# A change to a kernel

A Trainium2 kernel in raw Bass. Each change is traced through the code before it is run; then its result is given, and at the end why.

## The inputs

From the reference program:

~~~python
kernel_name = 'mk_prb_d1_jaxref_r8_8197c9'
_drawn_inputs = setup_inputs
def setup_inputs(seed: int=0):
    np.random.seed(seed)
    _w = jnp.asarray
    def _L0_attn_setup():
        import jax, jax.numpy as jnp
        import numpy as np
        D_MODEL = 256
        H = 16
        D_K = D_MODEL // H
        key = jax.random.key(seed)
        ks = jax.random.split(key, 9)
        b, n, d = (2, 256, D_MODEL)
        s = 1.0 / np.sqrt(d)
        return {'x': jax.random.normal(ks[0], (b, n, d), jnp.float32), 'Wq': jax.random.normal(ks[1], (d, d), jnp.float32) * s, 'bq': jax.random.normal(ks[2], (d,), jnp.float32) * 0.01, 'Wk': jax.random.normal(ks[3], (d, d), jnp.float32) * s, 'bk': jax.random.normal(ks[4], (d,), jnp.float32) * 0.01, 'Wv': jax.random.normal(ks[5], (d, d), jnp.float32) * s, 'bv': jax.random.normal(ks[6], (d,), jnp.float32) * 0.01, 'Wo': jax.random.normal(ks[7], (d, d), jnp.float32) * s, 'bo': jax.random.normal(ks[8], (d,), jnp.float32) * 0.01}
    _L0_attn_in = _L0_attn_setup()
    def _L0_ffn_setup():
        import jax, jax.numpy as jnp
        import numpy as np
        H = 256
        E = 16
        K = 4
        I = 176
        IS = 176 * 2
        B, S = (1, 128)
        key = jax.random.key(seed)
        ks = jax.random.split(key, 9)
        scale = 0.02
        return {'hidden_states': jax.random.normal(ks[0], (B, S, H), dtype=jnp.float32), 'gate_w': jax.random.normal(ks[1], (E, H), dtype=jnp.float32) * scale, 'w_gate': jax.random.normal(ks[2], (E, H, I), dtype=jnp.float32) * scale, 'w_up': jax.random.normal(ks[3], (E, H, I), dtype=jnp.float32) * scale, 'w_down': jax.random.normal(ks[4], (E, I, H), dtype=jnp.float32) * scale, 'sw_gate': jax.random.normal(ks[5], (H, IS), dtype=jnp.float32) * scale, 'sw_up': jax.random.normal(ks[6], (H, IS), dtype=jnp.float32) * scale, 'sw_down': jax.random.normal(ks[7], (IS, H), dtype=jnp.float32) * scale}
    _L0_ffn_in = _L0_ffn_setup()
    _d = {'L0_attn_x': _L0_attn_in['x'], 'L0_attn_Wq': _L0_attn_in['Wq'], 'L0_attn_bq': _L0_attn_in['bq'], 'L0_attn_Wk': _L0_attn_in['Wk'], 'L0_attn_bk': _L0_attn_in['bk'], 'L0_attn_Wv': _L0_attn_in['Wv'], 'L0_attn_bv': _L0_attn_in['bv'], 'L0_attn_Wo': _L0_attn_in['Wo'], 'L0_attn_bo': _L0_attn_in['bo'], 'L0_ffn_gate_w': _L0_ffn_in['gate_w'], 'L0_ffn_w_gate': _L0_ffn_in['w_gate'], 'L0_ffn_w_up': _L0_ffn_in['w_up'], 'L0_ffn_w_down': _L0_ffn_in['w_down'], 'L0_ffn_sw_gate': _L0_ffn_in['sw_gate'], 'L0_ffn_sw_up': _L0_ffn_in['sw_up'], 'L0_ffn_sw_down': _L0_ffn_in['sw_down']}
    _x0 = _d['L0_attn_x']
    _d['L0_attn_x'] = jax.random.normal(jax.random.fold_in(jax.random.key(seed), 1), (4, 1024, 256), dtype=_x0.dtype)
    del _x0
    return _d
def setup_inputs(seed=0):
    import zlib
    import numpy as np
    out = dict(_drawn_inputs(seed))
    spreads = {}
    factors = {'L0_attn_bq': 64.0,
     'L0_attn_bk': 64.0,
     'L0_attn_bv': 36.409,
     'L0_attn_bo': 39.848,
     'L0_ffn_gate_w': 8.0,
     'L0_ffn_w_gate': 8.0,
     'L0_ffn_w_up': 8.0,
     'L0_ffn_w_down': 7.998,
     'L0_ffn_sw_gate': 2.907,
     'L0_ffn_sw_up': 2.878,
     'L0_ffn_sw_down': 2.875,
     'L0_attn_Wq': 3.5,
     'L0_attn_Wk': 3.512,
     'L0_attn_Wv': 2.761}
    for name, (base, spread) in spreads.items():
        noise = np.random.default_rng([zlib.crc32(name.encode()), seed]).standard_normal(out[name].shape)
        drawn = base * np.exp(spread * noise) if base else spread * noise
        out[name] = jnp.asarray(drawn.astype(out[name].dtype))
    for name, factor in factors.items():
        out[name] = (out[name] * factor).astype(out[name].dtype)
    return out
~~~

## The kernel

This version passes the check below. Parts that the changes do not touch are left out, as marked.

~~~python
from contextlib import ExitStack
import concourse.bass as bass
from concourse import mybir
F32 = mybir.dt.float32
F16 = mybir.dt.float16
BF16 = mybir.dt.bfloat16
I32 = mybir.dt.int32
U32 = mybir.dt.uint32
ALU = mybir.AluOpType
ACT = mybir.ActivationFunctionType
AX = mybir.AxisListType
P = 128
XS = 64.0
WS = 256.0
HS = 8.0
# ... lines 16 to 20 left out
NB = 3
MASKED = -1e30
LN_EPS = 1e-5
def token_mixer_with_experts(nc, x, wq, bq, wk, bk, wv, bv, wo, bo,
                             gate_w, w_gate, w_up, w_down, sw_gate, sw_up, sw_down, out):
    B, N, D = x.shape
    T = B * N
    E, _, I = w_gate.shape
    SH = sw_gate.shape[1] // I
    EW = E + SH
    H, DK = 16, D // 16
    TOPK = 4
    HC = D // P
    IP = I // 2
    TT = T // P
    CH = 512
    NCH = T // CH
    TPC = CH // P
    HG = H // 4
    NG = B * HG
    KT = N // P
    QC = N // CH
    UT = T * TOPK // P + E
    RS = UT * P
    STK = TERMS * DK
    STM = STK + 2
# ... lines 47 to 58 left out
    with keep:
        def alloc(ctx):
            def sb(name, shape, dt=F32):
                return ctx.enter_context(nc.sbuf_tensor(name, shape, dt))
# ... lines 63 to 67 left out
        sb, _, sem = alloc(keep)
        ident16 = sb("ident16", [P, P], F16)
        idh = sb("idh", [P, 2, P], BF16)
        ident = sb("ident", [P, P])
# ... lines 72 to 74 left out
        maskq = sb("maskq", [P, 2, P], BF16)
        maskk = sb("maskk", [P, 2, P], BF16)
# ... lines 77 to 89 left out
        s.rsum_d, s.alloc, s.ident16, s.idh, s.ident, s.gu_w, s.dn_w, s.woP = rsum_d, alloc, ident16, idh, ident, gu_w, dn_w, woP
        s.maskq, s.maskk, s.logits, s.entry, s.slot_i, s.tile_e, s.B, s.N = maskq, maskk, logits, entry, slot_i, tile_e, B, N
        s.D, s.T, s.E, s.I, s.SH, s.EW, s.H, s.DK = D, T, E, I, SH, EW, H, DK
        s.TOPK, s.HC, s.IP, s.TT, s.CH, s.NCH, s.TPC, s.HG = TOPK, HC, IP, TT, CH, NCH, TPC, HG
        s.NG, s.KT, s.QC, s.UT, s.RS, s.STK, s.STM = NG, KT, QC, UT, RS, STK, STM
# ... lines 95 to 103 left out
def load_keys_and_queries(sp, s, g):
    b, hg, buf = g // s.HG, g % s.HG, g % NB
    for e in range(2):
        for dst, src, blocks in ((s.Ks, s.k_d, ((0, 0), (1, 1), (2, 0))), (s.Qs, s.q_d, ((0, 0), (1, 0), (2, 1)))):
            for n, a in blocks:
                r = 64 * e + n * s.DK
                sp.dma_start(dst[r:r + s.DK, buf].rearrange("r j t -> r (j t)"),
                             src[b, a, hg, e].rearrange("r j t -> r (j t)")).then_inc(s.qk_in[buf], 16)
QK_LOADS = 12
def load_values(sp, s, g):
    b, hg, buf = g // s.HG, g % s.HG, g % NB
    sp.dma_start(s.Vs[:, buf, 0:s.KT * s.VW], s.v_d[b, hg]).then_inc(s.v_in[buf], 16)
def prepare(nc, s):
    D, E, HC, H, DK, TT, TPC, CH, NCH = s.D, s.E, s.HC, s.H, s.DK, s.TT, s.TPC, s.CH, s.NCH
    I, IP, HG, SH = s.I, s.IP, s.HG, s.SH
# ... lines 119 to 121 left out
    with ExitStack() as ctx:
        sb, ps, sem = s.alloc(ctx)
# ... lines 124 to 178 left out
        def _(sp):
# ... lines 180 to 190 left out
            for hg in range(HG):
                for h in range(4):
                    r = (4 * hg + h) * DK
                    sp.dma_start(s.woP[32 * h:32 * h + DK, hg, :], s.wo[r:r + DK, :]).then_inc(wo_in, 16)
# ... lines 195 to 225 left out
        def _(pool):
            def load_x(p, src):
                pool.dma_start(X[:, p], src.rearrange("(j p) d -> p j d", p=P)).then_inc(x_in[p], 16)
            def load_expert(n, g, u, d):
                pool.dma_start(gu[:, n, :, 0, :], g.rearrange("(c p) i -> p c i", p=P)).then_inc(gu_in[n], 16)
                pool.dma_start(gu[:, n, :, 1, :], u.rearrange("(c p) i -> p c i", p=P)).then_inc(gu_in[n], 16)
                pool.dma_start(dn[:, n], d.rearrange("(c p) n -> p c n", p=IP)).then_inc(gu_in[n], 16)
# ... lines 233 to 249 left out
            for b in range(NB):
                pool.memset(s.Vs[:, b, s.KT * s.VW:], 0.0)
# ... lines 252 to 254 left out
            def halves(t, compare, fill, sign):
# ... lines 256 to 263 left out
            halves(s.idh, ALU.not_equal, 1.0, 1)
            halves(s.maskq, ALU.is_ge, MASKED, 1)
            halves(s.maskk, ALU.is_ge, MASKED, -1)
            def step(c, p, first, last):
# ... lines 268 to 270 left out
                for n in range(EPC):
                    e = c * EPC + n
                    pool.wait_ge(lo_made, 2 * (c * EPC + n + 1))
                    load_expert(n, *(w[bass.ds(e, 1)].rearrange("o r c -> (o r) c") for w in (s.w_gate, s.w_up, s.w_down)))
# ... lines 275 to 278 left out
        def expert_parts(c, n):
            e = slice(E + n, E + n + 1) if c is None else bass.ds(c * EPC + n, 1)
# ... lines 281 to 283 left out
        def _(act):
            def root(c):
                act.wait_ge(rv_done, c + 1)
                act.activation(rstd[:, :], rv[:, :], ACT.Sqrt, scale=XS * XS).then_inc(rstd_done, 1)
# ... lines 288 to 293 left out
            def columns(c, p):
                for j in range(TPC):
                    if j % 2 == 0:
                        act.wait_ge(turned, TPC * c + j + 2)
                    if j == 0 and not (isinstance(c, int) and c < 2):
                        act.wait_ge(xt_st, 16 * (c - 1))
                        act.wait_ge(v_done, 2 * (c - 1))
                    act.activation(XT[:, p, j].rearrange("p a c t -> p (a c t)"), tp[j // 2][:, j % 2],
                                   ACT.Copy).then_inc(xt_done, 1)
            def weights_high(c, n):
                (gh, _), (dh, _) = expert_parts(c, n)
                done = 0 if c is None else c + 1
                act.wait_ge(gu_in[n], 48 * (done + 1))
                act.activation(gh, gu[:, n], ACT.Copy, scale=WS).then_inc(hi_made, 1)
                act.activation(dh, dn[:, n], ACT.Copy, scale=WS).then_inc(hi_made, 1)
            def product(c, i):
# ... lines 310 to 313 left out
                act.activation(F[:, i % 2], qk[i % 2][:, :], ACT.Identity, scale=QS / (XS * WS), bias=bias)
                if not (isinstance(c, int) and c == 0):
                    act.wait_ge(qk_st[i], 16 * c)
                act.activation(F2[:, i, 0], qk[i % 2][:, :], ACT.Identity, scale=QS / (XS * WS),
                               bias=bias).then_inc(f1_done, 1)
            def step(c, p, first, last):
# ... lines 320 to 327 left out
                if more(p, last):
                    columns(c + 1, 1 - p)
                act.wait_ge(lg_done, c + 1)
                act.activation(s.logits[:, bass.ds(c * TPC, TPC), :], lg[:, :, :], ACT.Copy,
                               scale=1.0 / (XS * WS)).then_inc(lg_out, 1)
# ... lines 333 to 335 left out
            for i in range(2):
                for h in range(HC):
                    to = F[:, i, h * D:(h + 1) * D].rearrange("p (g e r j) -> p e g r j", g=HG, e=2, j=2)
                    of = w32[:, i, h].rearrange("p (g j e r) -> p e g r j", g=HG, e=2, j=2)
                    for e in range(2):
                        act.activation(to[:, e], of[:, e], ACT.Copy, scale=WS).then_inc(w_scaled, 1)
# ... lines 342 to 344 left out
            act.activation(w16[:, 2, 0], w32[:, 2], ACT.Copy, scale=WS).then_inc(w_hi, 1)
            act.wait_ge(gt_out, 1)
            act.activation(g16[:, 0], gT32[:, :, :], ACT.Copy, scale=WS).then_inc(w_hi, 1)
            act.wait_ge(b_scaled, 1)
            rows_high(0, 0)
            columns(0, 0)
            for n in range(SH):
# ... lines 352 to 354 left out
        def _(dve):
# ... lines 356 to 371 left out
            def normalise(c, p):
# ... lines 373 to 375 left out
                newton(c, 2, dve.tensor_scalar(nw[:, 2], nw[:, 1], -0.5 / (XS * XS), 1.5, ALU.mult, ALU.add))
# ... lines 377 to 389 left out
            def values(c, i):
# ... lines 391 to 393 left out
                for g in range(HG):
                    gc = slice(4 * g * DK, 4 * (g + 1) * DK)
                    dve.scalar_tensor_tensor(
                        out=Vg[:, g, 2 * i:2 * i + 2, :, 0:DK],
                        in0=vp[i][:, :, gc].rearrange("p j (h e) -> p j h e", h=4), scalar=1.0 / (XS * WS),
                        in1=bvb[:, gc].rearrange("p (j h e) -> p j h e", j=1, h=4).broadcast_to([P, 2, 4, DK]),
                        op0=ALU.mult, op1=ALU.add).then_inc(v_out, 1)
            def weights_low(c, n):
                (gh, gl), (dh, dl) = expert_parts(c, n)
                done = n if c is None else SH + c * EPC + n
                dve.wait_ge(hi_made, 2 * done + 1)
                dve.scalar_tensor_tensor(out=gl, in0=gu[:, n], scalar=WS, in1=gh,
                                         op0=ALU.mult, op1=ALU.subtract).then_inc(lo_made, 1)
                dve.wait_ge(hi_made, 2 * done + 2)
                dve.scalar_tensor_tensor(out=dl, in0=dn[:, n], scalar=WS, in1=dh,
                                         op0=ALU.mult, op1=ALU.subtract).then_inc(lo_made, 1)
            def step(c, p, first, last):
# ... lines 411 to 431 left out
            dve.scalar_tensor_tensor(out=w16[:, 2, 1], in0=w32[:, 2], scalar=WS, in1=w16[:, 2, 0],
                                     op0=ALU.mult, op1=ALU.subtract).then_inc(w_lo, 1)
            dve.wait_ge(w_hi, 4)
            dve.scalar_tensor_tensor(out=g16[:, 1], in0=gT32[:, :, :], scalar=WS, in1=g16[:, 0],
# ... lines 436 to 440 left out
            for n in range(SH):
# ... lines 442 to 444 left out
        def _(pe):
# ... lines 446 to 456 left out
            def step(c, p, first, last):
# ... lines 458 to 474 left out
                for j in range(TPC):
                    terms = [(a, b, h) for a in range(2) for b in range(2) for h in range(HC)]
                    for n, (a, b, h) in enumerate(terms):
# ... lines 478 to 493 left out
            for c in range(HC):
                last = pe.transpose(gt[:, c], g32[:, c * P:(c + 1) * P], s.ident[0:E, 0:E])
# ... lines 496 to 499 left out
def route(nc, s):
    TT, E, TOPK, UT, RS = s.TT, s.E, s.TOPK, s.UT, s.RS
    with ExitStack() as ctx:
        sb, ps, sem = s.alloc(ctx)
# ... lines 504 to 535 left out
        UC = (UT + P - 1) // P
# ... lines 537 to 552 left out
        def _(pool):
# ... lines 554 to 561 left out
            pool.iota(zslot[:, :, 0], [[0, UT]], base=s.T, channel_multiplier=1)
# ... lines 563 to 571 left out
        def _(sp):
# ... lines 573 to 576 left out
        def _(act):
# ... lines 578 to 580 left out
        def _(pe):
# ... lines 582 to 590 left out
        def _(dve):
# ... lines 592 to 612 left out
            then(dve.scalar_tensor_tensor(out=s.entry[:, :, :].bitcast(F32)[:, :, 1].rearrange("p (t k) -> p t k", k=TOPK),
                                          in0=top8[:, :, 0:TOPK], scalar=1.0 / (HS * WS),
# ... lines 615 to 649 left out
            then(dve.tensor_scalar(pt_f[:, :], pf, float(UT), None, ALU.mult))
            then(dve.scalar_tensor_tensor(out=slot_f[:, :], in0=hi_f[:, :], scalar=1.0 - P * UT, in1=pt_f[:, :],
# ... lines 652 to 654 left out
            dve.tensor_copy(s.tile_e[:, :], te_p[:, :, :].rearrange("p c t -> p (c t)")[:, 0:UT]).then_inc(routed, 1)
def attention_and_experts(nc, s):
    D, N, B, H, DK, HG, NG, KT, QC, CH, TT = s.D, s.N, s.B, s.H, s.DK, s.HG, s.NG, s.KT, s.QC, s.CH, s.TT
    STK, STM, VW = s.STK, s.STM, s.VW
    E, SH, I, IP, HC, UT, TOPK, T = s.E, s.SH, s.I, s.IP, s.HC, s.UT, s.TOPK, s.T
    Qs, Ks, Vs, qk_in, v_in = s.Qs, s.Ks, s.Vs, s.qk_in, s.v_in
    assert N == 2 * CH and HG == 4 and QC == 2
    with ExitStack() as ctx:
        sb, ps, sem = s.alloc(ctx)
        PB = 3
        probs = sb("probs", [P, PB, 4 * CH])
        part = sb("part", [P, 2, 2, 2, 2, KT])
        rmax = sb("rmax", [P, 2, 4 * KT])
        nm = sb("nm", [4 * KT, 2, 2, P], F16)
# ... lines 669 to 673 left out
        YA = sb("YA", [P, KT, D])
        slots = sb("slots", [P, UT, 2], I32)
        GB, AHEAD = 8, 6
        XG = sb("XG", [P, GB, 2, HC, P], F16)
        XC = sb("XC", [P, 2, 2, HC, P], F16)
# ... lines 679 to 685 stand in the diff
        smp = ps("smp", [P, 2, CH])
        stp = ps("stp", [P, 2, CH])
        pvp = ps("pvp", [P, CH])
# ... lines 689 to 695 stand in the diff
        wop = outs[:, 1]
        last_tiles = [smp[:, 0, 0:D], smp[:, 1, 0:D], stp[:, 0, 0:D], stp[:, 1, 0:D], gup[:, 0:D], turn[:, 0:D], yp,
                      pvp[:, 0:D]]
# ... lines 699 to 711 stand in the diff
                out += [(j, ((0, 0, P, 0), (2, 0, 3 * P, P))),
                        (j, ((1, 0, 2 * P, 0), (5, CH, 2 * P, 2 * P))),
                        (j, ((3, 0, CH, 0),)), (j, ((4, 0, CH, 0),)), (j, ((5, 0, CH, 0),)),
# ... lines 715 to 717 left out
        MAXP = max_pieces()
        MP = len(MAXP)
        STEPS = [(q, t, max(0, t * P - q * CH)) for q in range(QC) for t in range((q + 1) * CH // P)]
        NST = len(STEPS)
# ... lines 722 to 743 stand in the diff
        mT_done = sem("mT_done"); nm_a = sem("nm_a"); nm_done = sem("nm_done"); nm_in = sem("nm_in")
        st_done = sem("st_done"); exp_done = sem("exp_done"); pv_done = sem("pv_done"); oe_done = sem("oe_done")
        sums_in = sem("sums_in"); rec_done = sem("rec_done"); rec_st = sem("rec_st"); rb_in = sem("rb_in")
# ... lines 747 to 750 left out
        xp_done = sem("xp_done"); xc_done = sem("xc_done"); gu_done = sem("gu_done"); th_done = sem("th_done")
        sg_done = sem("sg_done"); hf_done = sem("hf_done"); hT_done = sem("hT_done"); hh_done = sem("hh_done"); hl_done = sem("hl_done")
        y_done = sem("y_done"); yo_done = sem("yo_done"); added = sem("added")
# ... lines 754 to 756 left out
        def _(pool):
# ... lines 758 to 760 left out
            pool.dma_start(s.out[T:T + P, :], YA[:, 0]).then_inc(added, 16)
# ... lines 762 to 772 left out
            def scatter_add(r):
                pool.wait_ge(yo_done, TT + r + 1)
                pool.wait_ge(added, 16 * adds_before(r))
                pool.indirect_dma_start(s.out, bass.IndirectOffsetOnAxis(ap=slots[:, r, 0:1], axis=0),
                                        Y[:, r % YB], None, compute_op=ALU.add).then_inc(added, 16)
            def add_attention(b, h, adds):
                t0 = h * KT // 2
                pool.wait_ge(ya_done, b * KT + t0 + KT // 2)
                pool.wait_ge(added, 16 * adds)
                row = (b * KT + t0) * P
                pool.dma_start(s.out[row:row + CH, :].rearrange("(t p) d -> p t d", p=P),
                               YA[:, t0:t0 + KT // 2], accum_op=ALU.add).then_inc(added, 16)
# ... lines 785 to 787 left out
                pool.wait_ge(out_st[i], 16 * TT // YB)
            for r in range(UT):
# ... lines 790 to 799 stand in the diff
        @block.sync
        def _(sp):
            def send_max(g):
                sp.wait_ge(nm_done, g + 1)
                for e in range(2):
                    for a in range(2):
                        row = 64 * e + STK + a
                        sp.dma_start(Qs[row:row + 1, g % NB].rearrange("o j (t q) -> o (j t) q", q=P),
                                     nm[2 * KT * e:2 * KT * (e + 1), g % 2, a, :]).then_inc(nm_in, 16)
# ... lines 809 to 821 left out
            def shared_columns(t):
                if t >= 2:
                    sp.wait_ge(gu_done, SH * (t - 1))
# ... lines 825 to 827 left out
                    sp.wait_ge(yo_done, t - 1)
                sp.dma_start(xs[:, t % 2], s.xf[t * P:(t + 1) * P, :]).then_inc(xs_in[t % 2], 16)
# ... lines 830 to 841 stand in the diff
            for t in range(2):
                shared_columns(t)
                shared_rows(t)
            send_max(0)
            for g in range(NG):
                for n in range(SLOTS):
                    if n == 0 and g + 2 < NG:
                        if g:
                            sp.wait_ge(st_done, SLOTS * g)
# ... lines 851 to 853 left out
                    if n == 1 and g + 2 < NG:
                        if g:
                            sp.wait_ge(pv_done, NST * g)
# ... lines 857 to 883 stand in the diff
                    for e in range(2):
                        rows = slice(64 * e, 64 * e + STK)
                        last = pe.matmul(banks[:, e, col:col + w], Qs[rows, buf, j, t * P:(t + 1) * P],
                                         Ks[rows, buf, j, k0:k0 + w], start=i == 0, stop=k0 + w <= t * P,
# ... lines 888 to 900 stand in the diff
                q, t, q0 = STEPS[st]
                w = CH - q0
# ... lines 903 to 905 left out
                if SLOTS * g + n:
                    pe.wait_ge(exp_done, SLOTS * g + n)
                diag = t * P >= q * CH
                for i, j in enumerate(pairs):
                    for e in range(2):
                        rows = slice(64 * e, 64 * e + STM)
                        last = pe.matmul(stp[:, e, i * w:(i + 1) * w], Ks[rows, buf, j, t * P:(t + 1) * P],
                                         Qs[rows, buf, j, q * CH + q0:(q + 1) * CH], start=i == 0, stop=not diag,
# ... lines 914 to 921 stand in the diff
                w = CH - q0
                buf = g % NB
                if st == 0:
# ... lines 925 to 927 left out
                pe.wait_ge(exp_done, SLOTS * g + LAST[st] + 1)
                for h in range(4):
                    o = t * VW + h * (DK + 1)
                    last = pe.matmul(pvp[32 * h:32 * h + 32, q0:CH], Vs[:, buf, o:o + 2 * DK],
                                     probs[:, st % PB, h * w:(h + 1) * w], start=t == 0,
                                     stop=t == (q + 1) * CH // P - 1, tile_position=(0, 32 * h))
                last.then_inc(pv_done, 1)
            def project_groups(bank, t, begin, end):
                for hg in range(begin, end):
                    last = pe.matmul(bank, OT[:, hg, t * P:(t + 1) * P], s.woP[:, hg, :],
                                     start=hg == 0, stop=hg == HG - 1)
                return last
            def project(b, t, youts):
                if t == 0:
                    pe.wait_ge(ot_done, QC * HG * (b + 1))
                if b * KT + t:
                    pe.wait_ge(ya_done, b * KT + t)
                pe.wait_ge(yo_done, youts)
                project_groups(wop, t, 0, HG).then_inc(wo_done, 1)
            def weights_of(t, e, *ix):
                if isinstance(e, int):
# ... lines 949 to 971 stand in the diff
                        pe.wait_ge(xc_in[x % 2], 16 * (x // 2 + 1))
                else:
                    x = v - SU
                    pe.wait_ge(xc_done, x + 1)
                e = expert_of(v)
                n = 0
                for a, b in PASSES:
                    for h in range(HC):
                        last = pe.matmul(gup[:, 0:2 * I], XC[:, x % 2, a, h], weights_of(s.gu_w, e, b, h, slice(0, 2 * I)),
                                         start=n == 0, stop=n == 5)
                        n += 1
                last.then_inc(gu_done, 1)
            def turn_h(v):
# ... lines 985 to 995 stand in the diff
                if begin and v:
                    pe.wait_ge(yo_done, v // SH if v < SU else TT + v - SU)
                if projected:
                    pe.wait_ge(ya_done, projected)
                e = expert_of(v)
                n = 0
                for c in range(2):
                    for a, b in PASSES:
                        last = pe.matmul(yp, h16[:, v % 2, a, c], weights_of(s.dn_w, e, b, c, slice(0, D)),
                                         start=begin and n == 0, stop=end and n == 5)
                        n += 1
                last.then_inc(y_done, 1)
                if v >= SU:
# ... lines 1009 to 1050 stand in the diff
            for t in range(KT):
                if over[t]:
                    pe.wait_ge(*over[t])
                project_groups(last_tiles[t], t, 0, HG - 1)
            for t in range(KT):
                if t % (KT // QC) == 0:
                    pe.wait_ge(ot_done, QC * (NG - 1) + t // (KT // QC) + 1)
                project_groups(last_tiles[t], t, HG - 1, HG).then_inc(wo_done, 1)
        @block.vector
        def _(dve):
            def reduce_piece(g, m, banks):
                j, blocks = MAXP[m]
                dve.wait_ge(smax_done, MP * g + m + 1)
                for t, k0, w, col in blocks:
                    last = dve.tensor_reduce(part[:, g % 2, k0 // CH, :, j, t], banks[:, :, col:col + w], AX.X, ALU.max)
                last.then_inc(red_done, 1)
            def close_max(g):
                p = g % 2
                dve.wait_ge(red_done, MP * (g + 1))
                dve.tensor_tensor(rmax[:, p, :], part[:, p, 0].rearrange("p e j t -> p (e j t)"),
                                  part[:, p, 1].rearrange("p e j t -> p (e j t)"), ALU.max).then_inc(rmax_done, 1)
            def send_to_rows(g):
                p = g % 2
                dve.wait_ge(mT_done, g + 1)
                dve.tensor_scalar(nm[:, p, 0], mxp, -1.0 / ONES, None, ALU.mult).then_inc(nm_a, 1)
                dve.wait_ge(nm_a, g + 1)
                dve.scalar_tensor_tensor(out=nm[:, p, 1], in0=mxp, scalar=-1.0 / ONES, in1=nm[:, p, 0], op0=ALU.mult,
                                         op1=ALU.subtract).then_inc(nm_done, 1)
# ... lines 1079 to 1088 left out
            def normalise(g):
                b, hg = g // HG, g % HG
                dve.wait_ge(rb_in, 64 * (g + 1))
                if hg == 0 and b:
                    dve.wait_ge(wo_done, KT * b)
                for q in range(QC):
                    dve.tensor_tensor(OT[:, hg, q * CH:(q + 1) * CH], rb[:, q], oe[:, q], ALU.mult).then_inc(ot_done, 1)
            def silu_times_up(v):
                dve.wait_ge(th_done, v + 1)
# ... lines 1098 to 1106 stand in the diff
                dve.tensor_tensor(h16[:, v % 2, 1].rearrange("i c t -> i (c t)"), hp,
                                  h16[:, v % 2, 0].rearrange("i c t -> i (c t)"), ALU.subtract).then_inc(hl_done, 1)
            def shared_out(t):
                dve.wait_ge(y_done, SH * (t + 1))
                dve.wait_ge(xs_in[t % 2], 16 * (t // 2 + 1))
                if t >= YB:
                    dve.wait_ge(out_st[t % YB], 16 * (t // YB))
                dve.scalar_tensor_tensor(out=Y[:, t % YB], in0=yp, scalar=1.0 / (HS * WS), in1=xs[:, t % 2],
                                         op0=ALU.mult, op1=ALU.add).then_inc(yo_done, 1)
# ... lines 1116 to 1152 stand in the diff
                        normalise(g - 1)
                    if n == OUT0:
                        out_chunk(g, 0)
# ... lines 1156 to 1166 stand in the diff
        @block.scalar
        def _(act):
            def exps(g, n):
                st, pairs = SCP[n]
                w = CH - STEPS[st][2]
                act.wait_ge(st_done, SLOTS * g + n + 1)
                if n != LAST[st] or len(pairs) == 2:
                    if NST * g + st >= PB:
                        act.wait_ge(pv_done, NST * g + st - PB + 1)
                if len(pairs) == 2:
                    to = probs[:, st % PB, 0:4 * w].rearrange("p (j e w) -> p e j w", j=2, e=2)
                    of = stp[:, :, 0:2 * w].rearrange("p e (j w) -> p e j w", j=2)
                else:
                    j = pairs[0]
                    to = probs[:, st % PB, 2 * j * w:(2 * j + 2) * w].rearrange("p (e w) -> p e w", e=2)
                    of = stp[:, :, 0:w]
                act.activation(to, of, ACT.Exp, scale=float(DK) ** -0.5 / QS ** 2).then_inc(exp_done, 1)
            def gates(v):
                act.wait_ge(gu_done, v + 1)
                if v:
                    act.wait_ge(sg_done, v)
                act.activation(th[:, :], gup[:, 0:I], ACT.Tanh, scale=0.5 / (XS * WS)).then_inc(th_done, 1)
            def high_part(v):
                act.wait_ge(hT_done, v + 1)
                if v >= 2:
                    act.wait_ge(y_done, v - 1)
                act.activation(h16[:, v % 2, 0].rearrange("i c t -> i (c t)"), hp, ACT.Copy).then_inc(hh_done, 1)
            def columns(r):
# ... lines 1195 to 1200 stand in the diff
                    act.wait_ge(sl_in, 16)
                if r < YB:
                    act.wait_ge(out_st[r], 16 * TT // YB)
                else:
                    act.wait_ge(added, 16 * (adds_before(r - YB) + 1))
                weight = slots[:, :, :].bitcast(F32)[:, r, 1:2]
# ... lines 1207 to 1224 stand in the diff
        "L0_ffn_sw_gate", "L0_ffn_sw_up", "L0_ffn_sw_down"]
def kernel(**inputs):
    import numpy as _np
# ... lines 1228 to 1242 left out
~~~

## The check

Each version is built for the chip and then run in the instruction-level simulator with its race detector on. The run must end, and the outputs must be finite and agree with the reference within bounds. A version can fail by a data race, a semaphore race, a deadlock, NaN or inf, wrong values, a read of memory that it has not written, or a refusal by the build. The simulator fills memory that was never written with NaN and refuses most reads of bytes that still belong to an earlier tile.

## Change 1, to the kernel above

~~~diff
--- before.py
+++ after.py
@@ -679,7 +679,8 @@
         xs = sb("xs", [P, 2, D])
         th = sb("th", [P, I])
         sg = sb("sg", [P, I])
-        hf = sb("hf", [P, 2, I])
+        FB = 3
+        hf = sb("hf", [P, FB, I])
         h16 = sb("h16", [IP, 2, 2, 2, P], F16)
         YB = 4
         Y = sb("Y", [P, YB, D])
@@ -689,7 +690,7 @@
         gup = ps("gup", [P, CH])
         turn = ps("turn", [P, CH])
         outs = ps("outs", [P, 2, D])
-        mxp = gup[0:4 * KT, 3 * P:4 * P]
+        mxp = smp[0:4 * KT, 0, 0:P]
         xp = turn[:, 0:2 * P].bitcast(F16)
         hp = turn[0:IP, 2 * P:4 * P]
         yp = outs[:, 0]
@@ -699,13 +700,8 @@
         SLOTS = 20
         SU = TT * SH
         NV = SU + UT
-        B0U = SU // HG
-        BU = UT // (NG - HG)
-        RT = HG * BU
-        MAX_SLOTS = [1, 2, 3, 4, 4, 5, 6, 7, 8, 9, 9, 10, 11, 12, 13, 14, 15, 16]
-        TURN, FINISH, RECIPS, OUT0 = 17, 6, 3, 6
-        PROJECT_AT = {(0, 9): 0, (0, 11): 1, (0, 13): 2, (0, 15): 3, (0, 17): 4, (0, 19): 5, (1, 1): 6, (1, 3): 7}
-        HALF_AFTER = (8, 13)
+        TURN, FINISH, RECIPS, OUT0 = 18, 6, 3, 6
+        PROJECT_FROM = 8
         def max_pieces():
             out = []
             for j in range(2):
@@ -722,22 +718,49 @@
         SCP = []
         for st, (_, _, q0) in enumerate(STEPS):
             SCP += [(st, (0, 1))] if CH - q0 <= CH // 2 else [(st, (0,)), (st, (1,))]
-        assert len(SCP) == SLOTS and MP == len(MAX_SLOTS) == 18
+        assert len(SCP) == SLOTS and MP == TURN
         LAST = [max(n for n, x in enumerate(SCP) if x[0] == st) for st in range(NST)]
         def values_at(n):
             return [st for st in range(NST) if LAST[st] + 1 == n]
-        AT_16 = [n for n in range(SLOTS) if n not in (4, 9, 14, TURN)]
-        AT_12 = [j * SLOTS // 12 for j in range(12)]
-        assert B0U == len(AT_16) and BU == len(AT_12) and TURN not in AT_12
-        def unit_at(g, n):
-            at = AT_16 if g < HG else AT_12
-            if n not in at:
-                return None
-            return (g * B0U if g < HG else SU + (g - HG) * BU) + at.index(n)
+        def project_at(g, n):
+            k = g % HG * SLOTS + n - PROJECT_FROM
+            return k // 2 if g >= HG and k >= 0 and k % 2 == 0 and k // 2 < KT else None
+        def fixed_work(g, n):
+            st, pairs = SCP[n]
+            w = CH - STEPS[st][2]
+            work = 100 + len(pairs) * (w * 5 // 12 + (100 if w < CH or STEPS[st][1] == 4 * STEPS[st][0] else 0))
+            work += 330 if n < TURN and g + 1 < NG else 0
+            work += sum(200 + w * 7 // 6 for w in (CH - STEPS[x][2] for x in values_at(n)))
+            return work + (1750 if project_at(g, n) is not None else 0)
+        def spread_units():
+            halves = []
+            for v in range(NV + LAG):
+                halves += [(0, v)] * (v < NV) + [(1, v - LAG)] * (v >= LAG)
+            cost = [(880 if v < SU else 1200, 980)[h] for h, v in halves]
+            every = [(g, n) for g in range(NG) for n in range(SLOTS)]
+            per_slot = (sum(cost) + sum(fixed_work(g, n) for g, n in every)) / (len(every) - SPARE)
+            first, second, i, used = {}, {}, 0, 0
+            for k, x in enumerate(every):
+                used += fixed_work(*x)
+                for _ in range(2):
+                    if i < len(halves) and used + cost[i] / 2 <= per_slot * (k + 1) and x not in (first, second)[halves[i][0]]:
+                        (first, second)[halves[i][0]][x] = halves[i][1]
+                        used += cost[i]
+                        i += 1
+            assert i == len(halves)
+            return first, second
+        LAG, SPARE = 2, 4
+        FIRST, SECOND = spread_units()
+        second_slot = {v: g * SLOTS + n for (g, n), v in SECOND.items()}
+        def half_after(b, h):
+            last = (b + 1) * HG * SLOTS + PROJECT_FROM + h * KT + KT - 2
+            return max(v - 1 - SU for v in range(SU + 1, NV) if second_slot[v] <= last)
+        HALF_AFTER = {half_after(b, h): (b, h) for b in range(B - 1) for h in range(2)}
+        assert len(HALF_AFTER) == 2 * (B - 1)
         def adds_before(r):
-            return 1 + r + sum(1 for b in range(1, B) for k in HALF_AFTER if (b - 1) * RT + k < r)
+            return 1 + r + sum(1 for k in HALF_AFTER if k < r)
         def adds_before_half(b, h):
-            return adds_before((b - 1) * RT + HALF_AFTER[h] + 1) - 1
+            return adds_before(half_after(b, h) + 1) - 1
         ALL_ADDS = adds_before(UT)
         a_const = sem("a_const")
         smax_done = sem("smax_done"); red_done = sem("red_done"); rmax_done = sem("rmax_done")
@@ -790,10 +813,9 @@
                 scatter_add(r)
                 if r + AHEAD < UT:
                     gather(r + AHEAD)
-                b, k = r // RT + 1, r % RT
-                if k in HALF_AFTER:
-                    h = HALF_AFTER.index(k)
-                    add_attention(b - 1, h, adds_before_half(b, h))
+                if r in HALF_AFTER:
+                    b, h = HALF_AFTER[r]
+                    add_attention(b, h, adds_before_half(b, h))
             for h in range(2):
                 add_attention(B - 1, h, ALL_ADDS)
             pool.wait_ge(added, 16 * (ALL_ADDS + 2))
@@ -830,12 +852,12 @@
             def store_shared(t):
                 sp.wait_ge(yo_done, t + 1)
                 sp.dma_start(s.out[t * P:(t + 1) * P, :], Y[:, t % YB]).then_inc(out_st[t % YB], 16)
-            def after_unit(v):
+            def after_first(v):
                 if v < SU and v % SH == SH - 1 and v // SH + 2 < TT:
                     shared_columns(v // SH + 2)
-                d = v - 2
-                if 0 <= d < SU and d % SH == SH - 1:
-                    t = d // SH
+            def after_second(v):
+                if 0 < v <= SU and (v - 1) % SH == SH - 1:
+                    t = (v - 1) // SH
                     store_shared(t)
                     if t + 2 < TT:
                         shared_rows(t + 2)
@@ -857,27 +879,32 @@
                         load_values(sp, s, g + 2)
                     if n == RECIPS + 1 and g:
                         spread_reciprocals(g - 1)
-                    if n == TURN + 1 and g + 1 < NG:
+                    if n == TURN and g + 1 < NG:
                         send_max(g + 1)
-                    v = unit_at(g, n)
-                    if v is not None:
-                        after_unit(v)
+                    if (g, n) in FIRST:
+                        after_first(FIRST[g, n])
+                    if (g, n) in SECOND:
+                        after_second(SECOND[g, n])
             send_sums(NG - 1)
             spread_reciprocals(NG - 1)
             for i in range(YB):
                 sp.wait_ge(out_st[i], 16 * TT // YB)
         @block.tensor
         def _(pe):
-            def masks(bank, e, col, mask):
-                for a in range(2):
-                    last = pe.matmul(bank[:, col:col + P], s.idh[64 * e:64 * e + 64, a], mask[64 * e:64 * e + 64, a],
-                                     start=False, stop=a == 1, tile_position=(64 * e, 0), skip_group_check=True)
+            def masks(banks, col, mask, halves):
+                for a, begin, end in halves:
+                    for e in range(2):
+                        rows = slice(64 * e, 64 * e + 64)
+                        last = pe.matmul(banks[:, e, col + begin:col + end], s.idh[rows, a], mask[rows, a, begin:end],
+                                         start=False, stop=True, tile_position=(64 * e, 0), skip_group_check=True)
                 return last
             def max_piece(g, m, banks, reduced):
                 j, blocks = MAXP[m]
                 buf = g % NB
                 if m == 0:
                     pe.wait_ge(qk_in[buf], 16 * QK_LOADS * (g // NB + 1))
+                    if g:
+                        pe.wait_ge(nm_done, g)
                 if reduced > 0:
                     pe.wait_ge(red_done, reduced)
                 for i, (t, k0, w, col) in enumerate(blocks):
@@ -888,13 +915,10 @@
                                          tile_position=(64 * e, 0), skip_group_check=True)
                 for t, k0, w, col in blocks:
                     if k0 + w == (t + 1) * P:
-                        for e in range(2):
-                            last = masks(banks[:, e], e, col + w - P, s.maskq)
+                        last = masks(banks, col + w - P, s.maskq, ((0, 0, P), (1, P // 2, P)))
                 last.then_inc(smax_done, 1)
-            def turn_max(g, units):
+            def turn_max(g):
                 pe.wait_ge(rmax_done, g + 1)
-                if units:
-                    pe.wait_ge(hf_done, units)
                 pe.transpose(mxp, rmax[:, g % 2, :], s.ident[:, :]).then_inc(mT_done, 1)
             def score_piece(g, n):
                 st, pairs = SCP[n]
@@ -914,8 +938,7 @@
                                          tile_position=(64 * e, 0), skip_group_check=True)
                 if diag:
                     for i, j in enumerate(pairs):
-                        for e in range(2):
-                            last = masks(stp[:, e], e, i * w, s.maskk)
+                        last = masks(stp, i * w, s.maskk, ((1, 0, P), (0, 0, P // 2)))
                 last.then_inc(st_done, 1)
             def values(g, st):
                 q, t, q0 = STEPS[st]
@@ -949,23 +972,26 @@
                     return t[(slice(None), e) + ix]
                 return t[(slice(None), bass.ds(e, 1)) + ix].rearrange("p o i -> p (o i)")
             experts = {}
+            turned_rows, turned_h = [0], [0]
             def turn_rows(r):
                 q = r % GB
                 pe.wait_ge(xg_in[q], 16 * (r // GB + 1))
-                pe.wait_ge(hl_done, SU + r - 2)
+                pe.wait_ge(hl_done, turned_h[0])
+                if turned_rows[0]:
+                    pe.wait_ge(xc_done, turned_rows[0])
                 for a in range(2):
                     for h in range(HC):
                         o = (a * HC + h) * P
                         last = pe.transpose(xp[:, o:o + P], XG[:, q, a, h], s.ident16[:, :])
                 last.then_inc(xp_done, 1)
+                turned_rows[0] += 1
+            def load_expert(r):
                 experts[r] = pe.value_load(s.tile_e[0:1, r:r + 1], min_val=0, max_val=E - 1)
             def expert_of(v):
                 return E + v % SH if v < SU else experts[v - SU]
-            def gate_up(v, maxima):
+            def gate_up(v):
                 if v:
                     pe.wait_ge(hf_done, v)
-                if maxima:
-                    pe.wait_ge(nm_done, maxima)
                 if v < SU:
                     x = v // SH
                     if v % SH == 0:
@@ -985,11 +1011,12 @@
                 pe.wait_ge(hf_done, v + 1)
                 if v:
                     pe.wait_ge(hl_done, v)
-                if v + 2 >= SU and v + 2 < NV:
-                    pe.wait_ge(xc_done, v + 2 - SU + 1)
+                if turned_rows[0]:
+                    pe.wait_ge(xc_done, turned_rows[0])
                 for c in range(2):
-                    last = pe.transpose(hp[:, c * P:(c + 1) * P], hf[:, v % 2, c * IP:(c + 1) * IP], s.ident[:, :])
+                    last = pe.transpose(hp[:, c * P:(c + 1) * P], hf[:, v % FB, c * IP:(c + 1) * IP], s.ident[:, :])
                 last.then_inc(hT_done, 1)
+                turned_h[0] += 1
             def down(v, projected):
                 begin, end = (v % SH == 0, v % SH == SH - 1) if v < SU else (True, True)
                 pe.wait_ge(hl_done, v + 1)
@@ -1009,42 +1036,43 @@
                     del experts[v - SU]
             for m in range(MP):
                 max_piece(0, m, (smp, stp)[m % 2], m - 1)
-            turn_max(0, 0)
+            turn_max(0)
             pe.wait_ge(red_done, MP)
             projected = 0
             youts = 0
             for g in range(NG):
-                b, hg = g // HG, g % HG
                 for n in range(SLOTS):
-                    pieces = [m for m in range(MP) if MAX_SLOTS[m] == n and g + 1 < NG]
-                    if pieces:
-                        max_piece(g + 1, pieces[0], smp, MP * (g + 1) + pieces[0])
+                    a, z = FIRST.get((g, n)), SECOND.get((g, n))
+                    def second_half():
+                        turn_h(z)
+                        if z:
+                            down(z - 1, projected)
+                        return z // SH if z <= SU else TT + z - SU
+                    if a is not None and z is not None:
+                        youts = second_half()
+                    if n < TURN and g + 1 < NG:
+                        max_piece(g + 1, n, smp, MP * (g + 1) + n)
                     score_piece(g, n)
-                    v = unit_at(g, n)
-                    if v is not None:
-                        if SU <= v + 1 < NV:
-                            turn_rows(v + 1 - SU)
-                        gate_up(v, min(g + 2, NG) if n > TURN else g + 1)
-                        if v >= 2:
-                            down(v - 2, projected if b else 0)
-                            youts = (v - 1) // SH if v - 2 < SU else TT + v - 1 - SU
-                        if v >= 1:
-                            turn_h(v - 1)
-                    for m in pieces[1:]:
-                        max_piece(g + 1, m, smp, MP * (g + 1) + m)
                     if n == TURN and g + 1 < NG:
-                        turn_max(g + 1, (unit_at(g, TURN - 1) or unit_at(g, TURN - 2)) + 1)
-                    if b and (hg, n) in PROJECT_AT:
-                        project(b - 1, PROJECT_AT[hg, n], youts)
+                        turn_max(g + 1)
+                    t = project_at(g, n)
+                    if t is not None:
+                        project(g // HG - 1, t, youts)
                         projected += 1
+                    if a is not None:
+                        if SU <= a + 1 < NV:
+                            turn_rows(a + 1 - SU)
+                        gate_up(a)
+                    elif z is not None:
+                        youts = second_half()
                     if n == 0 and g:
                         values(g - 1, NST - 1)
                     for st in values_at(n):
                         values(g, st)
+                    if a is not None and SU <= a + 2 < NV:
+                        load_expert(a + 2 - SU)
             values(NG - 1, NST - 1)
-            down(NV - 2, projected)
-            turn_h(NV - 1)
-            down(NV - 1, 0)
+            down(NV - 1, projected)
             pe.wait_ge(ot_done, QC * (NG - 1))
             over = [(red_done, MP * NG), None, (exp_done, SLOTS * NG), None, (hf_done, NV), (hl_done, NV),
                     (yo_done, TT + UT), (oe_done, QC * NG)]
@@ -1098,9 +1126,9 @@
                 dve.scalar_tensor_tensor(out=sg[:, :], in0=th[:, :], scalar=1.0, in1=gup[:, 0:I],
                                          op0=ALU.add, op1=ALU.mult).then_inc(sg_done, 1)
                 dve.wait_ge(sg_done, v + 1)
-                if v >= 2:
-                    dve.wait_ge(hT_done, v - 1)
-                dve.scalar_tensor_tensor(out=hf[:, v % 2], in0=sg[:, :], scalar=0.5 * HS / (XS * WS) ** 2,
+                if v >= FB:
+                    dve.wait_ge(hT_done, v - FB + 1)
+                dve.scalar_tensor_tensor(out=hf[:, v % FB], in0=sg[:, :], scalar=0.5 * HS / (XS * WS) ** 2,
                                          in1=gup[:, I:2 * I], op0=ALU.mult, op1=ALU.mult).then_inc(hf_done, 1)
             def low_part(v):
                 dve.wait_ge(hh_done, v + 1)
@@ -1116,37 +1144,35 @@
             def attention_out(b, t):
                 dve.wait_ge(wo_done, b * KT + t + 1)
                 if t % (KT // 2) == 0:
-                    dve.wait_ge(added, 16 * (adds_before_half(b, t // (KT // 2)) + 1 if b else 1))
+                    dve.wait_ge(added, 16 * (adds_before_half(b - 1, t // (KT // 2)) + 1 if b else 1))
                 dve.tensor_copy(YA[:, t], wop).then_inc(ya_done, 1)
-            def after_down(v):
-                if v < SU and v % SH == SH - 1:
-                    shared_out(v // SH)
+            def after_second(v):
+                if 0 < v <= SU and (v - 1) % SH == SH - 1:
+                    shared_out((v - 1) // SH)
             dve.wait_ge(a_const, 1)
             for m in range(MP):
                 reduce_piece(0, m, (smp, stp)[m % 2])
             close_max(0)
             send_to_rows(0)
             for g in range(NG):
-                b, hg = g // HG, g % HG
                 for n in range(SLOTS):
-                    pieces = [m for m in range(MP) if MAX_SLOTS[m] == n and g + 1 < NG]
-                    v = unit_at(g, n)
-                    if v is not None and v >= 2:
-                        low_part(v - 2)
-                    if pieces:
-                        reduce_piece(g + 1, pieces[0], smp)
-                    if n == MAX_SLOTS[-1] and g + 1 < NG:
-                        close_max(g + 1)
-                    if v is not None:
-                        silu_times_up(v)
-                        if v >= 2:
-                            after_down(v - 2)
-                    for m in pieces[1:]:
-                        reduce_piece(g + 1, m, smp)
+                    a, z = FIRST.get((g, n)), SECOND.get((g, n))
+                    if a is not None and z is not None:
+                        low_part(z)
+                        after_second(z)
+                    if n < TURN and g + 1 < NG:
+                        reduce_piece(g + 1, n, smp)
+                        if n == TURN - 1:
+                            close_max(g + 1)
                     if n == TURN and g + 1 < NG:
                         send_to_rows(g + 1)
-                    if b and (hg, n) in PROJECT_AT:
-                        attention_out(b - 1, PROJECT_AT[hg, n])
+                    if project_at(g, n) is not None:
+                        attention_out(g // HG - 1, project_at(g, n))
+                    if a is not None:
+                        silu_times_up(a)
+                    elif z is not None:
+                        low_part(z)
+                        after_second(z)
                     if n == RECIPS and g:
                         reciprocals(g - 1)
                     if n == FINISH and g:
@@ -1156,11 +1182,9 @@
                     if n == 0 and g:
                         out_chunk(g - 1, 1)
             out_chunk(NG - 1, 1)
-            low_part(NV - 2)
-            low_part(NV - 1)
             reciprocals(NG - 1)
             normalise(NG - 1)
-            dve.wait_ge(added, 16 * (adds_before_half(B - 1, 1) + 1))
+            dve.wait_ge(added, 16 * (adds_before_half(B - 2, 1) + 1))
             for t in range(KT):
                 dve.wait_ge(wo_done, TT - KT + t + 1)
                 dve.tensor_copy(YA[:, t], last_tiles[t]).then_inc(ya_done, 1)
@@ -1195,6 +1219,10 @@
                 act.wait_ge(xp_done, r + 1)
                 act.wait_ge(gu_done, SU + r - 1)
                 act.activation(XC[:, r % 2].rearrange("p a c t -> p (a c t)"), xp, ACT.Copy).then_inc(xc_done, 1)
+            def second_half(v):
+                high_part(v)
+                if v - 1 >= SU:
+                    routed_out(v - 1 - SU)
             def routed_out(r):
                 act.wait_ge(y_done, SU + r + 1)
                 if r == 0:
@@ -1207,18 +1235,16 @@
                 act.activation(Y[:, r % YB], yp, ACT.Copy, scale=weight).then_inc(yo_done, 1)
             for g in range(NG):
                 for n in range(SLOTS):
+                    a, z = FIRST.get((g, n)), SECOND.get((g, n))
+                    if a is not None and z is not None:
+                        second_half(z)
                     exps(g, n)
-                    v = unit_at(g, n)
-                    if v is not None:
-                        if SU <= v + 1 < NV:
-                            columns(v + 1 - SU)
-                        gates(v)
-                        if v - 2 >= SU:
-                            routed_out(v - 2 - SU)
-                        if v >= 1:
-                            high_part(v - 1)
-            routed_out(UT - 2)
-            high_part(NV - 1)
+                    if a is not None:
+                        if SU <= a + 1 < NV:
+                            columns(a + 1 - SU)
+                        gates(a)
+                    elif z is not None:
+                        second_half(z)
             routed_out(UT - 1)
 _INS = ["L0_attn_x", "L0_attn_Wq", "L0_attn_bq", "L0_attn_Wk", "L0_attn_bk", "L0_attn_Wv", "L0_attn_bv",
         "L0_attn_Wo", "L0_attn_bo", "L0_ffn_gate_w", "L0_ffn_w_gate", "L0_ffn_w_up", "L0_ffn_w_down",
~~~

### Trace

1. Hunks in order.
   - `hf` grows to `FB = 3` buffers, +704 B per partition.
   - `mxp` moves from `gup` to `smp` bank 0, partitions 0-31.
   - The slot tables give way to `spread_units`, which yields `FIRST` and `SECOND`, plus `project_at` and `HALF_AFTER`.
   - Pool takes `HALF_AFTER` as a map. SP's `send_max` moves from slot 19 to 18, and `after_unit` splits in two.
   - PE: masks by halves, a new `nm_done` wait in `max_piece`, `turn_max` loses `hf_done`, counters guard the `turn` bank, `load_expert` is separate, the loop is reordered.
   - DVE and ACT loops follow the same halves.

2. Sizes: B=4, N=1024, HG=4, NG=16, KT=8, NST=12, SLOTS=20, TT=32, SH=2, SU=64, UT=4096·4/128+16=144, NV=208, MP=18=TURN. PSUM is smp 2 + stp 2 + pvp, gup, turn, outs = 8 banks, unchanged.

3. `mxp` in `smp`. Could the transpose hit a bank DVE still reads? `turn_max(g)` waits `rmax_done` g+1. `close_max` raises it after `red_done` MP·(g+1), so every piece is read. Could piece 0 of the next group overwrite `mxp` early? `max_piece(g+1,0)` waits `nm_done` g+1, which is raised by the second read of `mxp`. At g=0 that is `nm_done` ≥ 1 from `send_to_rows(0)`. Dropping `hf_done` from `turn_max` and `nm_done` from `gate_up` is consistent, since `gup` no longer holds `mxp`. At the tail, the entry of `last_tiles[0]` in `over` is `red_done`. However, `down(NV-1)` waits `hl_done` NV, raised by a DVE instruction well after `send_to_rows(15)` in DVE's strict FIFO.

4. Masks. `idh[rows, a]` with fill 1 appears to pick output rows 64a..64a+63 (the body of `halves` is left out). For queries on partitions, rows 64-127 are masked only where k > q ≥ 64, so columns 64..127 suffice for a=1; a=0 is full. For keys on partitions, keys 0-63 are masked only where q < k < 64, hence columns 0..63 for a=0. Both agree with the tuples. Each e stays in its own bank, so the two row tiles never share one. Every mask has `start=False`, so it adds where bits are set; `stop` has no hardware effect by the Trainium skill's PSUM page.

5. Order of halves: (0,0),(0,1),(0,2),(1,0),(0,3),(1,1)... A slot takes at most one of each kind, and all engines run z first if both are present. With (0,v),(1,v-2) in one slot, z=v-2 was computed earlier, so the reorder is safe. `silu_times_up(v)` waits `hT_done` v-2, meaning `turn_h(v-3)`; second v-3 precedes first v in the list, and PE issues it first even in a shared slot. The three `hf` buffers therefore suffice without deadlock.

6. `turn` bank. `turn_h(z)` waits `hf_done` z+1, `hl_done` z and `xc_done` equal to rows turned. `turn_rows` waits `hl_done` equal to the count of `turn_h`, and the previous `xc_done`. In a shared slot PE runs `turn_h(z)`, ACT `high_part(z)`, DVE `low_part(z)`, then PE `turn_rows`. ACT's `routed_out` between them needs `y_done` from `down(z-1)`, which PE issued earlier. No cycle, and no reader overlaps a writer.

7. `outs` is one 2 KiB bank for both `yp` and `wop`. Does `project_groups`, whose `start` clears that bank's bits, land between `down` of an even and an odd shared unit? That would lose a partial sum. The first projection is (4,8), slot 88. Fixed work per group is 7432 + 5940 + 7423 = 20795. All fixed work is 15·20795 + 14855 + 42000 = 368780. Halves cost 64·1860 + 144·2180 = 432960. `per_slot` = 801740/316 ≈ 2537. By the end of slot 82, the budget is 210580 and fixed work 83180 + 2973 = 86153, leaving 124427. Through second 64, which runs `down(63)`, halves need 119040 + 3600 + 980 = 123620. So it fits around slot 82 or 83, before 88. Typical slots offer about 1500 against a cap of 1860, so the placer keeps up. Every later `down` starts and ends its group.

8. Readers of that bank. `down` waits `ya_done` projected. `project` waits `yo_done` youts: for z>64 this is TT+z-SU, exactly the routed outputs through r=z-1-SU. ACT and DVE reads are thus kept apart. The final `down` now passes `projected`=24.

9. `project_at`: t=0..5 at n=8..18 of g=4b, t=6,7 at n=0,2 of the next group. `normalise(4b)` rewrites `OT` at n=6 after `wo_done` 8b, satisfied by n=2. `project(t=0)` needs `normalise(4b-1)` at n=6, ahead of n=8. Both orderings hold.

10. Pool. `half_after` picks r whose second slot is no later than the half's last projection, slot 80(b+1)+14+8h. `add_attention` blocks scatter r+1. `routed_out(R)` waits for scatter R-4, so it blocks only at R ≥ r+5, several seconds after that slot. Gather r+7 is needed by first r+6, which comes after second r+3 and so after the projection. `adds_before_half` subtracts the half itself; the waits add it back. DVE's tail uses half (2,1), the last key. Every `added` operation waits for the earlier count until the final two disjoint halves.

11. Experts and XC. `load_expert` runs at a=62 for r=0, two firsts ahead of use. `columns(0)` at a=63 waits `gu_done` 63, past units 60 and 61, which read buffer 0. r=1 waits 64, past units 62 and 63. About seven expert values live at once, against four before. The register limit is not printed.

12. SP. `send_max(g+1)` at slot 18 waits `nm_done`, which DVE raises in that slot from PE's earlier `turn_max`. `after_first` waits a `gate_up` of that slot; `store_shared` waits that slot's `shared_out`. `shared_rows` sits two tiles ahead of its reader. Nothing depends on a later slot.

13. Ends. Seconds reach 207. `routed_out` covers r=0..142 in the loop and 143 after it; PE's last `down(207)` matches. The spare of four slots, about 10148, lets the placer finish for the assert.

14. Forecast: no fault follows. The riskiest new access is `mxp` in `smp` bank 0, closed by `pe.wait_ge(nm_done, g)`. Next is the projection sharing `yp`'s bank, closed by the slot arithmetic of step 7. Left-out waits and register space are the remaining doubt.

Verdict before the run: it passes the check (chance of passing: 79 in 100).

### Result

The version passed the check. It also gave the right result on a Trainium2 chip.

## Why change 1 passed

A near version failed with a data race:

~~~text
PsumBankConflict: PSUM bank conflict (core 0): PE WRITE(turn) and the earlier Activation READ(turn) both use PSUM bank 6, partitions 0-31, and nothing orders them: the earlier instruction is Activation instruction #397 and engine PE is only synchronized with Activation instructions through #396.
Prior Instruction I-33768 : ACT Activation wait:S[gu_done]>=63 out=[dt.float16@XC_set:[[1024, 128], [1, 512]]] in=[dt.float16@turn_set:[[1024, 128], [1, 512]], 0, 1, 0] func=ActivationFunctionType.Copy  update:S[xc_done]++1
[cut]
~~~

From that version to this one:

~~~diff
--- before.py
+++ after.py
@@ -978,4 +978,6 @@
                 pe.wait_ge(xg_in[q], 16 * (r // GB + 1))
                 pe.wait_ge(hl_done, turned_h[0])
+                if turned_rows[0]:
+                    pe.wait_ge(xc_done, turned_rows[0])
                 for a in range(2):
                     for h in range(HC):
@@ -1143,5 +1145,5 @@
                 dve.wait_ge(wo_done, b * KT + t + 1)
                 if t % (KT // 2) == 0:
-                    dve.wait_ge(added, 16 * (adds_before_half(b, t // (KT // 2)) + 1 if b else 1))
+                    dve.wait_ge(added, 16 * (adds_before_half(b - 1, t // (KT // 2)) + 1 if b else 1))
                 dve.tensor_copy(YA[:, t], wop).then_inc(ya_done, 1)
             def after_second(v):
@@ -1183,5 +1185,5 @@
             reciprocals(NG - 1)
             normalise(NG - 1)
-            dve.wait_ge(added, 16 * (adds_before_half(B - 1, 1) + 1))
+            dve.wait_ge(added, 16 * (adds_before_half(B - 2, 1) + 1))
             for t in range(KT):
                 dve.wait_ge(wo_done, TT - KT + t + 1)
~~~

The riskiest place is the `turn` bank. `xp` and `hp` share it, and the slot planner now decides which halves come between two row transposes.

The old loop ran `turn_h(v - 1)` in every unit. `turn_h(62)` followed `turn_rows(0)` and waited for `xc_done` 1 before `turn_rows(1)` could write.

Now a second half sharing a slot with a first runs before that first. If second 61 shares the slot of first 63, `turn_h(61)` precedes `turn_rows(0)`. If the next slot holds first 64 alone, no `turn_h` separates rows 0 and 1.

`pe.wait_ge(xc_done, turned_rows[0])` in `turn_rows` closes this: row 1 waits until ACT has copied row 0 out of `xp`.

In `turn_rows` the near version lacks only that wait; its other two differing lines change counts of `added` and do not touch this bank. Its message names an ACT Copy from `turn` to `XC` waiting `gu_done` 63, which is `columns(0)`, since SU + 0 - 1 = 63. It says PE is synchronised with Activation only through #396, one short of that read, #397. The PE writer is not named; likely it is `turn_rows(1)`, since `turn_h` already waits `xc_done`. That placement of halves is an inference.

The rule comes from the message and the Trainium skill's PSUM page: two engines on one bank and quadrant must be ordered.

The trace in hindsight. The forecast was right. Step 6 decided it: "the previous `xc_done`" is the line whose absence raced in the near version.

Step 1, "`send_max` moves from slot 19 to 18", is false: the old test was `n == TURN + 1` with TURN 17, so it was slot 18 already.

Step 11, "About seven expert values live at once", is false: when first a loads a+2, second a-3 has run and `down(a-4)` has deleted its entry, leaving a-3 to a+2, at most six.

Step 5, "all engines run z first if both are present", is false for SP, which calls `after_first` before `after_second`; it holds for PE, DVE and ACT, which is what the step's argument uses.

Step 7, "around slot 82 or 83", is late: the planner tests half of a cost, and 122640 + 490 = 123130 already fits the 123380 left by the end of slot 81. The conclusion, before 88, stands.

The other totals recount, 801740 and 123620 among them. Step 4 rested on the left-out body of `halves`. The pass settles that doubt and the register doubt for this build.

To carry over. When a schedule change makes the interleaving of two producers of one PSUM bank vary, check that each producer itself waits for the last read of the other's data and of its own previous data, rather than relying on an instruction that used to stand between them.
